# A change to a kernel

A Trainium2 kernel in raw Bass. Each change is traced through the code before it is run; then its result is given, and at the end why.

## The inputs

The reference program's inputs, by name, type and shape:

~~~text
x: float32 [2048, 256]
adj: float32 [2048, 2048]
L0_gnn_Wq: float32 [256, 2048]
L0_gnn_Wk: float32 [256, 2048]
L0_gnn_Wv: float32 [256, 2048]
L0_gnn_Wout: float32 [2048, 256]
L1_gnn_W1: float32 [256, 64]
L1_gnn_W2: float32 [64, 64]
L1_gnn_W3: float32 [256, 64]
L1_gnn_U1: float32 [2, 256, 256]
L1_gnn_U2: float32 [2, 256, 256]
L1_gnn_U3: float32 [2, 256, 256]
L1_gnn_gamma: float32 [256]
L1_gnn_beta: float32 [256]
L2_gnn_W: float32 [256, 256]
L2_gnn_b: float32 [256]
L3_gnn_weight: float32 [256, 256]
~~~

## The kernel

This version passes the check below. Parts that the changes do not touch are left out, as marked.

~~~python
from contextlib import ExitStack
import concourse.bass as bass
from concourse import mybir
F32 = mybir.dt.float32
F16 = mybir.dt.float16
BF16 = mybir.dt.bfloat16
I32 = mybir.dt.int32
U32 = mybir.dt.uint32
ALU = mybir.AluOpType
ACT = mybir.ActivationFunctionType
X = mybir.AxisListType.X
ABSMAX = bass.bass_isa.ReduceOp.absmax
# ... lines 13 to 15 left out
T = N // P
# ... lines 17 to 28 left out
X_SCALE = 1024.0
P_NUC = 0.9
ADJ_AHEAD = 4
G = 4
# ... lines 33 to 63 left out
def build(nc, a, out):
# ... lines 65 to 69 left out
    with g:
# ... lines 71 to 108 left out
        with ExitStack() as c:
# ... lines 110 to 116 left out
            with ExitStack() as c1:
# ... lines 118 to 123 left out
                QT, KT = sb(c1, "logit_q", [P, N]), sb(c1, "logit_k", [P, N])
                for step in range(2):
                    X_ = (Y, XA)[step]
                    phase(refresh, f"qk{step}", acc if step == 0 else XA, X_, ident, halfp, norm=row_stats if step == 0 else None,
                          logits=(w1, w2, w3, QT, KT), raw=[a["L1_gnn_" + w] for w in ("W1", "W2", "W3")], parts=Xp, rows=X_SCALE, first=3 * step)
# ... lines 129 to 371 left out
def attend(nc, sb, ps, sem, wout, bias_d, acc, ident, winv, sc, WH, WL, hT_hi, hT_lo, row_mask, later, row_stats):
# ... lines 373 to 386 left out
    with ExitStack() as c:
        VT = [sb(c, f"vT_{n}", [P, KC, N], F16) for n in ("hi", "lo")]
        QT = [sb(c, f"qT_{n}", [P, KC, N], F16) for n in ("hi", "lo")]
        KT = [sb(c, f"kT_{n}", [P, KC, N], F16) for n in ("hi", "lo")]
# ... lines 391 to 405 left out
        L = [ps(c, f"logits{n}", [P, 2 * BANK]) for n in range(2)]
# ... lines 407 to 421 left out
        with block:
# ... lines 423 to 479 left out
            def _(pe):
                def project(h, n, halves=(0, 1)):
# ... lines 482 to 518 left out
                    if n == 3 and 0 in halves:
                        pe.wait_ge(wo_hi_s, h + 1)
                        pe.wait_ge(wo_lo_s, h + 2)
                    if n in (0, 3):
                        for u in halves:
# ... lines 524 to 596 left out
            def _(s):
                def exp(i, par):
                    s.wait_ge(maxed, i + 1)
                    nc.scalar.activation(masked(par), nb(par), ACT.Exp, bias=minus[:, 0:1], scale=1.0)
                    nc.scalar.activation(E[par][:, :], E[par][:, :], ACT.Exp, bias=nb(par), scale=sc[:, 0:1],
                                         accum_out=ssum(par)).then_inc(exped, 1)
                    s.wait_ge(exped, i + 1)
                    s.wait_ge(lo_s, i + LO_FREE)
                    s.wait_ge(hi_turned, 16 * i + 16)
                    nc.scalar.activation(EH[:, :], E[par][:, :], ACT.Copy, scale=P_SCALE).then_inc(hi_s, 1)
# ... lines 607 to 618 left out
                def begin(h):
# ... lines 620 to 623 left out
                    if isinstance(h, int) and h == 0:
                        evacuate(h, 3)
                        exp(T * h, 0)
                    else:
                        exp(T * h, 0)
                        evacuate(h, 3)
                    exp(T * h + 1, 1)
                def items(h):
                    with s.Fori(0, T // 2 - 1) as j:
                        for par in range(2):
                            exp(T * h + 2 * j + par + 2, par)
# ... lines 635 to 640 left out
            def _(v):
# ... lines 642 to 663 left out
                def peak(i, t, par, half, link):
                    v.wait_ge(scores, 2 * i + half + 1)
                    if half == 0:
                        v.wait_ge(bias_par[par], 8 * (i - par) + 16)
                    link.note(nc.vector.tensor_copy(spare[:, half:half + 1], minus[:, :]))
                    cols = slice(half * 2 * BANK, (half + 1) * 2 * BANK)
                    return nc.vector.tensor_tensor_reduce(
                        E[par][:, cols], L[half][:, :], B[par][:, cols], 1.0, (small[:, par, 6:7], m0(par))[half],
                        ALU.add, ALU.max, (m0(par), m1(par))[half])
                def peaks(i, t, par, link):
                    peak(i, t, par, 0, link).then_inc(logits_read, 1)
                    v.wait_ge(logits_read, 2 * i + 1 + READS_FREE)
                    peak(i, t, par, 1, link).then_inc(logits_read, 1)
# ... lines 677 to 694 left out
                def evacuate(h, n, halves=(0, 1)):
# ... lines 696 to 701 left out
                    if n in (0, 3):
                        for u in halves:
# ... lines 704 to 1150 left out
def refresh(nc, sb, ps, sem, name, src, dst, ident, halfp, norm=None, weight=None, onto=None, logits=None,
# ... lines 1152 to 1157 left out
    turn = weight is not None or logits is not None
    with ExitStack() as c:
# ... lines 1160 to 1170 left out
        if logits is not None:
            w1, w2, w3, QT, KT = logits
# ... lines 1173 to 1175 left out
        with block:
# ... lines 1177 to 1198 left out
            if turn:
                @block.tensor
                def _(pe):
# ... lines 1202 to 1210 left out
                    def products(b):
# ... lines 1212 to 1220 left out
                        if logits is not None:
# ... lines 1222 to 1236 left out
                    if logits is not None:
# ... lines 1238 to 1267 left out
            def _(v):
                link = Chain(v, dve)
                def read(b):
# ... lines 1271 to 1278 left out
                    if logits is not None:
# ... lines 1280 to 1317 left out
                if logits is not None:
# ... lines 1319 to 1321 left out
def nucleus(nc, sb, ps, sem, name, QT, KT, parts, out, ident, diffusion, next_logits, tail, ahead):
    weights, at_d, scales, ident16, y, sc, Xp, Xf, Xb, step = diffusion
# ... lines 1324 to 1327 left out
    (scores, peaked, exped, masked_s, rs_s, tp_s, hi_s, rest_s, lo_s, prod_s, out_s, minus_made) = (
        sem(f"{name}_{s}") for s in ("scores", "peaked", "exped", "masked", "kept_inverse", "turned", "hi", "rest", "lo", "product",
                                     "out", "minus_made"))
    (asked, flagged, pchain) = (sem(f"{name}_{s}") for s in ("asked", "flagged", "pool_chain"))
    (aimed, summed, hi_used) = (sem(f"{name}_{s}") for s in ("aimed", "summed", "at_hi_used"))
    (c_tp, c_xt, c_prod, c_read, c_done) = (sem(f"{name}_{s}") for s in ("after_tp", "after_xT", "after_product", "after_read", "after"))
    w1, w2, w3 = next_logits
    w2x, w3x = w2[:, :, :].rearrange("p a n -> p (a n)"), w3[:, :, :, :].rearrange("p k a n -> p k (a n)")
    (tail_s, tail_asked, tail_powed) = (sem(f"{name}_tail_{s}") for s in ("stats", "asked", "powed"))
    gb, halfp, row_stats, y_rstd = tail
    wbuf, _, x_d, x_here, w2_here, x_mv, x_rstd, w2_d, b2_d = ahead
    (x_asked, x_chain) = (sem(f"{name}_x_{s}") for s in ("asked", "chain"))
    DONE = T - G
    C = CUTS[step]
    LAST = T - G
    RING = (4, 1)[step]
    with ExitStack() as c:
        e = sb(c, name + "_e", [P, 2, G, N + 8])
        junk = sb(c, name + "_junk", [P, N + 8])
        eight = sb(c, name + "_eight", [P, 8])
        listed, spare = sb(c, name + "_listed", [P, G, 8]), sb(c, name + "_spare", [P, G, 8])
        void = junk[:, 0:N].bitcast(BF16).rearrange("p (a n) -> p a n", a=2)
        PT = [sb(c, f"{name}_pT{n}", [P, T, P], F16) for n in ("hi", "lo")]
        minus16 = sb(c, name + "_minus", [P, P], BF16)
        nmax, Z = sb(c, name + "_nmax", [P, T]), sb(c, name + "_Z", [P, T])
        rs = sb(c, name + "_rs", [P, T])
        small = sb(c, name + "_small", [P, 12, G])
        top, kept = sb(c, name + "_top", [P, G, 8]), sb(c, name + "_kept", [P, G, 8])
        pre = sb(c, name + "_prefix", [P, G, 8])
        one = sb(c, name + "_one", [P, 8])
        und, undT = sb(c, name + "_und", [P, 32]), sb(c, name + "_undT", [P, 32])
        cell = sb(c, name + "_cell", [1, 8])
        ask, got = sb(c, name + "_ask", [P, 2 * G]), sb(c, name + "_got", [P, 2 * G])
        if step:
            y_stats = sb(c, name + "_y_stats", [P, T - G, 6])
        flag = sb(c, name + "_flag", [P, 2 * G], I32)
        bounds = [sb(c, f"{name}_bounds{n}", [P, 2, 2, G]) for n in range(2)]
        point = [sb(c, f"{name}_point{n}", [P, 3, G]) for n in range(2)]
        above = [sb(c, f"{name}_above{n}", [P, G]) for n in range(2)]
        below = [sb(c, f"{name}_below{n}", [P, G]) for n in range(2)]
        left_out = sb(c, name + "_left_out", [P, 2, G])
        thr = [sb(c, f"{name}_thr{n}", [P, G]) for n in range(2)]
        goal = [sb(c, f"{name}_goal{n}", [P, G]) for n in range(2)]
        los, his = ([sb(c, f"{name}_{w}{n}", [P, G]) for n in range(2)] for w in ("lo", "hi"))
        side = sb(c, name + "_side", [P, 2, G])
        aside = [PT[n][:, :, :].rearrange("p a b -> p (a b)") for n in range(2)]
        minus_t, half_t, excess, signs = (sb(c, f"{name}_{w}", [P, G]) for w in ("minus_t", "half_t", "excess", "signs"))
        gap, work = sb(c, name + "_gap", [P, 2, G]), sb(c, name + "_work", [P, 4, G])
        FACTORS = (2, 3)[step]
        U = sb(c, name + "_u", [P, len(weights), KC, D])
        AH, AL = sb(c, name + "_at_hi", [P, T, P], F16), sb(c, name + "_at_lo", [P, T, P], F16)
        rsc = sb(c, name + "_rsc", [P, 2, T])
        xs, xT = sb(c, name + "_xs", [P, RING, 2, D]), sb(c, name + "_xsT", [P, FACTORS * D])
        cT = xT if step == 0 else sb(c, name + "_afterT", [P, D])
        AFTER = (((), range(0, 4), range(4, 6)), (range(0, 4), range(4, 8), range(8, 12)))[step]
        L = [ps(c, f"{name}_l{n}", [P, N]) for n in range(2)]
        TP = [L[1][:, n * BANK:(n + 1) * BANK] for n in range(2)]
        SP = L[1][:, 3 * BANK:4 * BANK]
        PR = [L[1][:, 2 * BANK:2 * BANK + D], SP[:, 0:D]]
        SUMS = [SP, L[1][:, 2 * BANK:3 * BANK]]
        WEIGHTED = TP[1][:, D:2 * D]
        BY_SUMS = (1, 3)[step]
        DIFFUSED = ((10, 13, T), (5, 9, 13))[step]
        b_, M, R, tstar, top8, done, x_, y_, z_, Gt, t_, short = (small[:, k, :] for k in range(12))
        def scores_in(i):
            return L[i % 2 if i < G else 0]
        block = nc.Block()
        with block:
            @block.sync
            def _(sp):
                for n, u in enumerate(weights):
                    sp.dma_start(U[:, n, :, :], u.rearrange("(k p) d -> p k d", p=P)).then_inc(u_loaded, 16)
                for t in range(T):
                    if t:
                        sp.wait_ge(hi_used, t)
                    sp.dma_start(AH[:, :, :].rearrange("p m n -> p (m n)"), at_d[t, :, 0:N]).then_inc(hi_loaded, 16)
                    if t:
                        sp.wait_ge(s_prod, len(jobs) * t)
                    sp.dma_start(AL[:, :, :].rearrange("p m n -> p (m n)"), at_d[t, :, N:2 * N]).then_inc(lo_loaded, 16)
                if step:
                    sp.dma_start(wbuf[:, :].rearrange("p (k n) -> p k n", k=KC), w2_d.rearrange("(k p) n -> p k n", p=P)).then_inc(w2_here, 16)
                    sp.dma_start(gb[0:1, 1, :], b2_d.rearrange("(a d) -> a d", a=1)).then_inc(w2_here, 16)
                    for b in range(DONE // 4):
                        sp.wait_ge(c_done, 4 * (b + 1))
                        sp.dma_start(out[:, 4 * b:4 * b + 4, :], x_d[:, 4 * b:4 * b + 4, :]).then_inc(x_here[b], 16)
                    sp.wait_ge(w2_here, 32)
                    for b in range(DONE // 4):
                        sp.wait_ge(x_here[b], 16)
            @block.tensor
            def _(pe):
                def product_hi(t, n):
                    rows = jobs[n][0]
                    if n == 0:
                        pe.wait_ge(hi_loaded, 16 * t + 16)
                        for g in range(3):
                            if t == DIFFUSED[g]:
                                pe.wait_ge(out_s, G * (g + 1))
                    for m in range(T):
                        for part in rows:
                            last = nc.tensor.matmul(SUMS[t % 2][:, n * D:(n + 1) * D], AH[:, m, :], part[:, m, :],
                                                    start=(m == 0 and part is rows[0]), stop=False)
                    if n == len(jobs) - 1:
                        last.then_inc(hi_used, 1)
                def product_lo(t, n):
                    rows = jobs[n][0]
                    if n == 0:
                        pe.wait_ge(lo_loaded, 16 * t + 16)
                    o = SUMS[t % 2][:, n * D:(n + 1) * D]
                    for m in range(T):
                        nc.tensor.matmul(o, AL[:, m, :], rows[0][:, m, :], start=False, stop=False)
                    for part in rows:
                        last = nc.tensor.matmul(o, ident16[:, :], part[:, t, :], start=False, stop=(part is rows[1]))
                    last.then_inc(s_prod, 1)
                def sums_first(t):
                    product_hi(t, 0)
                    if step:
                        product_lo(t, 0)
                def sums_second(t):
                    if step:
                        product_hi(t, 1)
                    product_lo(t, step)
                def turn_sums(t):
                    pe.wait_ge(xs_s, 2 * t + 2)
                    if t:
                        pe.wait_ge(y_s, t)
                    for n in range(2):
                        for k in range(KC):
                            last = nc.tensor.transpose(TP[0][:, n * D + k * P:n * D + (k + 1) * P], xs[:, t % RING, n, k * P:(k + 1) * P], ident[:, :])
                    for k in range(KC if FACTORS == 3 else 0):
                        last = nc.tensor.transpose(TP[1][:, k * P:(k + 1) * P], out[:, t, k * P:(k + 1) * P], ident[:, :])
                    last.then_inc(s_tp, 1)
                def weigh(t):
                    pe.wait_ge(s_xt, (FACTORS - 1) * (t + 1))
                    if t == 0:
                        pe.wait_ge(u_loaded, 16 * len(weights))
                    for n in range(FACTORS):
                        for k in range(KC):
                            nc.tensor.matmul(WEIGHTED, xT[:, n * D + k * P:n * D + (k + 1) * P], U[:, n, k, :],
                                             start=(n == k == 0), stop=False)
                    nc.tensor.matmul(WEIGHTED, ident[:, :], y[:, t, :], start=False, stop=True).then_inc(weighted, 1)
                def diffuse(tiles, follows):
                    for t in tiles:
                        sums_first(t)
                        if follows:
                            turn_sums(t - 1)
                        sums_second(t)
                        if follows:
                            weigh(t - 1)
                        follows = True
                def diffused(t):
                    turn_sums(t)
                    weigh(t)
                def logits(g, k):
                    i = G * g + k
                    if g or k >= 2:
                        pe.wait_ge(exped, i if g else i - 1)
                    for b in range(4):
                        last = nc.tensor.matmul(scores_in(i)[:, b * BANK:(b + 1) * BANK], QT[:, i * P:(i + 1) * P], KT[:, b * BANK:(b + 1) * BANK],
                                                start=True, stop=True)
                    last.then_inc(scores, 1)
                def multiply(g, k):
                    i = G * g + k
                    pe.wait_ge(masked_s, i + 1)
                    def tokens(q, m):
                        return in_order(e[:, g % 2, k, 0:N])[:, (4 * q + m) // 2, (4 * q + m) % 2, :]
                    def turn(q):
                        if 4 * i + q:
                            pe.wait_ge(hi_s, 4 * i + q)
                        for m in range(4):
                            last = nc.tensor.transpose(TP[0][:, m * P:(m + 1) * P], tokens(q, m), ident[:, :])
                        last.then_inc(tp_s, 1)
                    def rest(q):
                        if 4 * i + q:
                            pe.wait_ge(lo_s, 4 * i + q)
                        for m in range(4):
                            nc.tensor.matmul(TP[1][:, m * P:(m + 1) * P], tokens(q, m), ident[:, :], is_transpose=True,
                                             start=(m == 0), stop=False)
                        pe.wait_ge(hi_s, 4 * i + q + 1)
                        nc.tensor.matmul(TP[1], minus16[:, :], PT[0][:, 4 * q:4 * q + 4, :].rearrange("p a b -> p (a b)"),
                                         start=False, stop=True).then_inc(rest_s, 1)
                    def times(q):
                        pe.wait_ge(lo_s, 4 * i + q + 1)
                        for m in range(4 * q, 4 * q + 4):
                            for x, y in ((0, 0), (0, 1), (1, 0)):
                                last = nc.tensor.matmul(PR[k % 2], PT[x][:, m, :], parts[y][:, m, :],
                                                        start=(m == 0 and x == y == 0), stop=(m == T - 1 and x == 1))
                        return last
                    if i == 0:
                        pe.wait_ge(minus_made, 1)
                    if k == 0 and g:
                        pe.wait_ge(c_done, sum(len(AFTER[n]) for n in range(g)))
                    if k == 0:
                        pe.wait_ge(y_s, DIFFUSED[g])
                    if i >= 2:
                        pe.wait_ge(out_s, i - 1)
                    turn(0)
                    rest(0)
                    turn(1)
                    rest(1)
                    times(0)
                    turn(2)
                    rest(2)
                    times(1)
                    turn(3)
                    rest(3)
                    times(2)
                    times(3).then_inc(prod_s, 1)
                def after(n):
                    tiles = (2 * n, 2 * n + 1) if step == 0 else (n,)
                    pe.wait_ge(out_s, tiles[-1] + 1)
                    if n:
                        pe.wait_ge(c_done, n)
                    for k in range(KC):
                        for m, t in enumerate(tiles):
                            o = (k * len(tiles) + m) * P
                            last = nc.tensor.transpose(TP[0][:, o:o + P], out[:, t, k * P:(k + 1) * P], ident[:, :])
                    last.then_inc(c_tp, 1)
                    pe.wait_ge(c_xt, n + 1)
                    if step:
                        for k in range(KC):
                            nc.tensor.matmul(TP[1][:, 0:D], cT[:, k * P:(k + 1) * P], U[:, 3, k, :], start=(k == 0), stop=False)
                        nc.tensor.matmul(TP[1][:, 0:D], ident[:, :], y[:, n, :], start=False, stop=True).then_inc(c_prod, 1)
                        return
                    for o, w in ((TP[1][0:64, 0:D], w1[:, :, :]), (TP[1][:, D:2 * D], w3x)):
                        for k in range(KC):
                            last = nc.tensor.matmul(o, w[:, k, :], cT[:, k * D:(k + 1) * D], start=(k == 0), stop=(k == 1))
                    last.then_inc(c_prod, 1)
                    pe.wait_ge(c_read, 2 * n + 1)
                    nc.tensor.matmul(TP[0][:, 0:D], w2x, QT[0:64, n * D:(n + 1) * D], start=True, stop=True).then_inc(c_prod, 1)
                def last_tiles():
                    def turn(k, q):
                        i = LAST + k
                        if q == 0:
                            pe.wait_ge(masked_s, i + 1)
                        if k:
                            pe.wait_ge(lo_s, 4 * (i - 1) + q + 1)
                        else:
                            pe.wait_ge(exped, T)
                        for m in range(4):
                            last = nc.tensor.transpose(L[0][:, q * BANK + m * P:q * BANK + (m + 1) * P],
                                                       in_order(e[:, 1, k, 0:N])[:, (4 * q + m) // 2, (4 * q + m) % 2, :], ident[:, :])
                        last.then_inc(tp_s, 1)
                    for q in range(4):
                        turn(0, q)
                    pe.wait_ge(y_s, T)
                    for k in range(G):
                        i = LAST + k
                        pe.wait_ge(out_s, i - 1)
                        for q in range(4):
                            pe.wait_ge(lo_s, 4 * i + q + 1)
                            for m in range(4 * q, 4 * q + 4):
                                for x, y in ((0, 0), (0, 1), (1, 0)):
                                    last = nc.tensor.matmul(PR[k % 2], PT[x][:, m, :], parts[y][:, m, :],
                                                            start=(m == 0 and x == y == 0), stop=(m == T - 1 and x == 1))
                            if q == 3:
                                last.then_inc(prod_s, 1)
                            if k + 1 < G:
                                turn(k + 1, q)
                        if step and k:
                            after(i - 1)
                    if step:
                        after(T - 1)
                for k in range(G):
                    logits(0, k)
                BESIDE = (range(0, 1), range(1, 2), range(2, 3), range(3, DIFFUSED[0]))
                for k in range(G):
                    logits(1, k)
                    diffuse(BESIDE[k], k > 0)
                diffused(DIFFUSED[0] - 1)
                logits(2, 0)
                for k in range(G):
                    multiply(0, k)
                    if k + 1 < G:
                        logits(2, k + 1)
                diffuse(range(DIFFUSED[0], DIFFUSED[1]), False)
                diffused(DIFFUSED[1] - 1)
                for n in AFTER[0]:
                    after(n)
                logits(3, 0)
                for k in range(G):
                    multiply(1, k)
                    if k + 1 < G:
                        logits(3, k + 1)
                diffuse(range(DIFFUSED[1], DIFFUSED[2]), False)
                diffused(DIFFUSED[2] - 1)
                for n in AFTER[1]:
                    after(n)
                for k in range(G):
                    multiply(2, k)
                if DIFFUSED[2] < T:
                    diffuse(range(DIFFUSED[2], T), False)
                    diffused(T - 1)
                for n in AFTER[2]:
                    after(n)
                last_tiles()
            @block.scalar
            def _(s):
                def rows_of(t):
                    if t == 0:
                        s.wait_ge(rsc_s, 2)
                    if step == 0 and t >= RING:
                        s.wait_ge(rest_cut, 2 * (t - RING + 1))
                    s.wait_ge(s_prod, len(jobs) * (t + 1))
                    for n in range(2):
                        o = (n if step else 0) * D
                        nc.scalar.activation(xs[:, t % RING, n, :], SUMS[t % 2][:, o:o + D], ACT.Copy, scale=rsc[:, n, t:t + 1]).then_inc(xs_s, 1)
                    if step == 0:
                        s.wait_ge(xs_s, 2 * t + 2)
                        for n, part in enumerate((Xf, Xb)):
                            nc.scalar.activation(part[0][:, t, :], xs[:, t % RING, n, :], ACT.Copy,
                                                 scale=X_SCALE if n == 0 else sc[:, 6:7]).then_inc(parts_s, 1)
                def turned_rows(t):
                    s.wait_ge(s_tp, t + 1)
                    nc.scalar.activation(xT[:, 0:2 * D], TP[0], ACT.Copy).then_inc(s_xt, 1)
                    if FACTORS == 3:
                        nc.scalar.activation(xT[:, 2 * D:3 * D], TP[1][:, 0:D], ACT.Copy).then_inc(s_xt, 1)
                def weighted_rows(t):
                    s.wait_ge(weighted, t + 1)
                    nc.scalar.activation(y[:, t, :], WEIGHTED, ACT.Copy).then_inc(y_s, 1)
                def results(tiles, follows):
                    for t in tiles:
                        if follows:
                            turned_rows(t - 1)
                        rows_of(t)
                        if follows:
                            weighted_rows(t - 1)
                        follows = True
                def last_result(t):
                    turned_rows(t)
                    weighted_rows(t)
                def exp(g, k):
                    i = G * g + k
                    s.wait_ge(peaked, i + 1)
                    nc.scalar.activation(e[:, g % 2, k, 0:N], scores_in(i)[:, :], ACT.Exp, bias=nmax[:, i:i + 1], scale=1.0,
                                         accum_out=Z[:, i:i + 1]).then_inc(exped, 1)
                def sums(g, n):
                    before = 2 * G * (BY_SUMS * (g - 1) + n)
                    s.wait_ge(exped, G * g + G)
                    s.wait_ge(aimed, BY_SUMS * (g - 1) + n + 1)
                    for k in range(G):
                        tile = e[:, g % 2, k, 0:N]
                        for x, (rule, to) in enumerate(((ACT.Relu, excess), (ACT.Sign, signs))):
                            done = before + 2 * k + x
                            if done > 1:
                                s.wait_ge(summed, done - 1)
                            nc.scalar.activation(aside[x], tile, rule, bias=minus_t[:, k:k + 1], scale=1.0, accum_out=to[:, k:k + 1]).then_inc(summed, 1)
                    s.wait_ge(summed, before + 2 * G)
                def halves(g, k):
                    i = G * g + k
                    for q in range(4):
                        to = [PT[x][:, 4 * q:4 * q + 4, :].rearrange("p a b -> p (a b)") for x in range(2)]
                        s.wait_ge(tp_s, 4 * i + q + 1)
                        nc.scalar.activation(to[0], TP[0], ACT.Copy, scale=P_SCALE).then_inc(hi_s, 1)
                        s.wait_ge(rest_s, 4 * i + q + 1)
                        nc.scalar.activation(to[1], TP[1], ACT.Copy, scale=P_SCALE).then_inc(lo_s, 1)
                def product(g, k):
                    i = G * g + k
                    s.wait_ge(rs_s, i + 1)
                    s.wait_ge(prod_s, i + 1)
                    nc.scalar.activation(out[:, i, :], PR[k % 2], ACT.Copy, scale=rs[:, i:i + 1]).then_inc(out_s, 1)
                def after(n):
                    s.wait_ge(c_tp, n + 1)
                    if step:
                        nc.scalar.activation(cT[:, :], TP[0][:, 0:D], ACT.Copy).then_inc(c_xt, 1)
                        s.wait_ge(c_prod, n + 1)
                        nc.scalar.activation(y[:, n, :], TP[1][:, 0:D], ACT.Copy).then_inc(c_done, 1)
                        return
                    nc.scalar.activation(cT[:, :], TP[0], ACT.Copy).then_inc(c_xt, 1)
                    s.wait_ge(c_prod, 2 * n + 1)
                    nc.scalar.activation(QT[0:64, n * D:(n + 1) * D], TP[1][0:64, 0:D], ACT.Copy).then_inc(c_read, 1)
                    nc.scalar.activation(in_order(KT[:, :])[:, n:n + 1, :, :], TP[1][:, D:2 * D].rearrange("d (c q p) -> d c q p", q=2, p=P),
                                         ACT.Copy).then_inc(c_read, 1)
                    s.wait_ge(c_prod, 2 * n + 2)
                    nc.scalar.activation(QT[:, n * D:(n + 1) * D], TP[0][:, 0:D], ACT.Copy).then_inc(c_done, 1)
                def last_halves(k):
                    i = LAST + k
                    for q in range(4):
                        s.wait_ge(tp_s, 4 * i + q + 1)
                        nc.scalar.activation(PT[0][:, 4 * q:4 * q + 4, :].rearrange("p a b -> p (a b)"), L[0][:, q * BANK:(q + 1) * BANK], ACT.Copy,
                                             scale=P_SCALE).then_inc(hi_s, 1)
                for k in range(G):
                    exp(0, k)
                BESIDE = (range(0, 1), range(1, 2), range(2, 3), range(3, G if step else DIFFUSED[0]))
                for k in range(G):
                    exp(1, k)
                    results(BESIDE[k], k > 0)
                if step:
                    sums(1, 0)
                    results(range(G, G + 1), True)
                    sums(1, 1)
                last_result(DIFFUSED[0] - 1)
                if step:
                    sums(1, 2)
                for k in range(G):
                    halves(0, k)
                    exp(2, k)
                    product(0, k)
                if step:
                    for n in range(BY_SUMS):
                        sums(2, n)
                        results(range(DIFFUSED[0] + n, DIFFUSED[0] + n + 1), n > 0)
                    results(range(DIFFUSED[0] + BY_SUMS, DIFFUSED[1]), True)
                else:
                    results(range(DIFFUSED[0], DIFFUSED[1]), False)
                last_result(DIFFUSED[1] - 1)
                for n in AFTER[0]:
                    after(n)
                for k in range(G):
                    halves(1, k)
                    exp(3, k)
                    product(1, k)
                if step:
                    for n in range(BY_SUMS):
                        sums(3, n)
                        results(range(DIFFUSED[1] + n, DIFFUSED[1] + n + 1), n > 0)
                    results(range(DIFFUSED[1] + BY_SUMS, DIFFUSED[2]), True)
                else:
                    results(range(DIFFUSED[1], DIFFUSED[2]), False)
                last_result(DIFFUSED[2] - 1)
                for n in AFTER[1]:
                    after(n)
                for k in range(G):
                    halves(2, k)
                    product(2, k)
                if DIFFUSED[2] < T:
                    results(range(DIFFUSED[2], T), False)
                    last_result(T - 1)
                for n in AFTER[2]:
                    after(n)
                last_halves(0)
                for k in range(G):
                    if k + 1 < G:
                        last_halves(k + 1)
                    product(3, k)
                    if step and k:
                        after(LAST + k - 1)
                if step:
                    after(T - 1)
            @block.gpsimd
            def _(pl):
                link = Chain(pl, pchain)
                def spread(n):
                    pl.wait_ge(asked, n)
                    link(nc.gpsimd.partition_all_reduce(got[:, :], ask[:, :], P, ABSMAX))
                    nc.gpsimd.tensor_copy(flag[:, :], got[:, :]).then_inc(flagged, 1)
                for n in range((9, 4)[step]):
                    spread(n + 1)
                if step:
                    pl.wait_ge(tail_asked, 1)
                    nc.gpsimd.tensor_tensor(y_rstd[:, 0:DONE], y_rstd[:, 0:DONE], halfp[:, 0:DONE], ALU.pow).then_inc(tail_powed, 1)
                    pl.wait_ge(x_asked, 1)
                    nc.gpsimd.tensor_tensor(x_rstd[:, 0:4], x_rstd[:, 0:4], halfp[:, 0:4], ALU.pow).then_inc(tail_powed, 1)
            @block.vector
            def _(v):
                left = v.alloc_register(name + "_left")
                def link(ins):
                    v.drain()
                def together(*instructions):
                    v.drain()
                def peak(g, k):
                    i = G * g + k
                    v.wait_ge(scores, i + 1)
                    nc.vector.tensor_reduce(nmax[:, i:i + 1], scores_in(i)[:, :], X, ALU.max, negate=True).then_inc(peaked, 1)
                def mass(g, k, compare, bound, to):
# ... lines 1792 to 1856 left out
                def rest_parts(*tiles):
                    for t in tiles:
                        v.wait_ge(parts_s, 2 * t + 2)
                        for r, part in enumerate((Xf, Xb)):
                            nc.vector.scalar_tensor_tensor(out=part[1][:, t, :], in0=xs[:, t % RING, r, :], scalar=X_SCALE if r == 0 else sc[:, 6:7],
                                                           in1=part[0][:, t, :], op0=ALU.mult, op1=ALU.subtract).then_inc(rest_cut, 1)
# ... lines 1863 to 1961 left out
                ALL, FIRST, SECOND = slice(0, G), slice(0, 2), slice(2, G)
                def resolve(g, n):
                    answered(n)
                    load(G)
                    with v.If(v.snap(left) > 0):
                        for k in range(G):
                            load(k)
                            retry(g, slice(k, k + 1))
                def mask(g, ks):
                    for k in range(ks.start, ks.stop):
                        nc.vector.scalar_tensor_tensor(out=e[:, g % 2, k, 0:N], in0=e[:, g % 2, k, 0:N], scalar=tstar[:, k:k + 1],
                                                       in1=e[:, g % 2, k, 0:N], op0=ALU.is_ge, op1=ALU.mult, accum_out=rs[:, G * g + k:G * g + k + 1])
                    v.drain()
                def exceeds(g, ks):
                    kept_sum = rs[:, G * g + ks.start:G * g + ks.stop]
                    link(nc.vector.tensor_tensor(x_[:, ks], kept_sum, goal[g % 2][:, ks], ALU.subtract))
                    link(nc.vector.tensor_tensor(x_[:, ks], x_[:, ks], tstar[:, ks], ALU.is_ge))
                    ask_any(x_[:, ks])
                def release(g, n, ks):
                    answered(n)
                    load(0)
                    with v.If(v.snap(left) > 0):
                        copies(ks)
                        rounds(ks)
                        any_row(x_[:, ks], 1)
                        load(1)
                        lists(*range(ks.start, ks.stop))
                        for k in range(ks.start, ks.stop):
                            first_of_ties(g, k)
                            v.drain()
                    nc.vector.memset(z_[:, ks], 0.0).then_inc(masked_s, ks.stop - ks.start)
                    v.wait_ge(masked_s, G * g + ks.stop)
                    inverse(g, ks)
                def look(g, behind={}):
                    look_tiles(g, ALL, behind)
                    if step == 0:
                        nc.vector.tensor_copy(ask[:, 0:G], z_)
                        ask_any(z_, G)
                        return
                    settle(g, ALL)
                    copies(ALL)
                    rounds(ALL)
                    nc.vector.tensor_copy(ask[:, 0:G], z_)
                    nc.vector.tensor_copy(ask[:, G:2 * G], x_).then_inc(asked, 1)
# ... lines 2006 to 2018 left out
                    for q in range(4):
                        v.wait_ge(hi_s, 4 * i + q + 1)
                        nc.vector.scalar_tensor_tensor(out=PT[1][:, 4 * q:4 * q + 4, :].rearrange("p a b -> p (a b)"),
                                                       in0=L[0][:, q * BANK:(q + 1) * BANK], scalar=P_SCALE,
                                                       in1=PT[0][:, 4 * q:4 * q + 4, :].rearrange("p a b -> p (a b)"),
                                                       op0=ALU.mult, op1=ALU.subtract).then_inc(lo_s, 1)
                nc.vector.tensor_scalar(rsc[:, 0, :], scales[:, 0, :], 1.0 / (X_SCALE * A_SCALE), None, ALU.mult).then_inc(rsc_s, 1)
                nc.vector.tensor_scalar(rsc[:, 1, :], scales[:, 1, :], 1.0 / (X_SCALE * A_SCALE) if step == 0 else sc[:, 7:8],
                                        1.0 if step == 0 else 1.0 / A_SCALE, ALU.mult, ALU.mult).then_inc(rsc_s, 1)
                nc.vector.tensor_scalar(minus16[:, :], ident[:, :], -1.0 / P_SCALE, None, ALU.mult).then_inc(minus_made, 1)
                nc.vector.memset(one[:, :], 1.0)
                for n in range(8):
                    nc.vector.memset(eight[:, n:n + 1], float(n))
                nc.vector.memset(ask[:, :], 0.0)
                nc.vector.memset(e[:, :, :, N:N + 8], -1.0)
                link(nc.vector.memset(und[:, :], 0.0))
                peak(0, 0)
                peak(0, 1)
                begin(0, range(0, 1))
                masses(0, range(0, 1))
                peak(0, 2)
                begin(0, range(1, 2))
                masses(0, range(1, 2))
                peak(0, 3)
                begin(0, range(2, 4))
                masses(0, range(2, 4))
                update(0, 0)
                if step == 0:
                    peak(1, 0)
                    cut(0, 1)
                    peak(1, 1)
                    rest_parts(0)
                    cut(0, 2)
                    peak(1, 2)
                    rest_parts(1)
                    cut(0, 3)
                    peak(1, 3)
                    rest_parts(2, 3)
                    look(0)
                    rest_parts(4, 5)
                    begin(1, range(G))
                    cut(1, 0)
                    rest_parts(6, 7)
                    resolve(0, 1)
                    mask(0, ALL)
                    exceeds(0, ALL)
                    rest_parts(8)
                    cut(1, 1)
                    release(0, 2, ALL)
                    rest_parts(9)
                    cut(1, 2)
                    peak(2, 0)
                    cut(1, 3)
                    peak(2, 1)
                    look(1, {1: lambda: peak(2, 2), 3: lambda: peak(2, 3)})
                    begin(2, range(G))
                    cut(2, 0)
                    rest_parts(10)
                    resolve(1, 3)
                    mask(1, ALL)
                    rest_parts(11)
                    exceeds(1, ALL)
                    cut(2, 1)
                    rest_parts(12)
                    release(1, 4, ALL)
                    cut(2, 2)
                    peak(3, 0)
                    cut(2, 3)
                    peak(3, 1)
                    look(2, {1: lambda: peak(3, 2), 3: lambda: peak(3, 3)})
                    begin(3, range(G))
                    cut(3, 0)
                    rest_parts(13)
                    resolve(2, 5)
                    mask(2, ALL)
                    rest_parts(14)
                    exceeds(2, ALL)
                    cut(3, 1)
                    rest_parts(15)
                    release(2, 6, ALL)
                    cut(3, 2)
                    cut(3, 3)
                    look(3)
                    resolve(3, 7)
                    mask(3, FIRST)
                    exceeds(3, FIRST)
                    mask(3, SECOND)
                    release(3, 8, FIRST)
                    exceeds(3, SECOND)
                    release(3, 9, SECOND)
                else:
                    def start_sums(g):
                        begin(g, range(G))
                        aim(g)
                    def next_sums(g, n):
                        update_from_sums(g, n)
                        aim(g)
                    cut(0, 1)
                    peak(1, 0)
                    cut(0, 2)
                    peak(1, 1)
                    cut(0, 3)
                    peak(1, 2)
                    cut(0, 4)
                    peak(1, 3)
                    cut(0, 5)
                    start_sums(1)
                    cut(0, 6)
                    look(0, {1: lambda: next_sums(1, 0)})
                    next_sums(1, 1)
                    keep(0, 1)
                    update_from_sums(1, 2)
                    peak(2, 0)
                    cut(1, 3)
                    peak(2, 1)
                    cut(1, 4)
                    peak(2, 2)
                    cut(1, 5)
                    peak(2, 3)
                    masses(1, range(0, 2))
                    start_sums(2)
                    masses(1, range(2, 4))
                    update(1, 6)
                    look(1, {2: lambda: next_sums(2, 0)})
                    next_sums(2, 1)
                    keep(1, 2)
                    update_from_sums(2, 2)
                    peak(3, 0)
                    cut(2, 3)
                    peak(3, 1)
                    cut(2, 4)
                    peak(3, 2)
                    cut(2, 5)
                    peak(3, 3)
# ... lines 2153 to 2156 left out
                    look(2, {2: lambda: next_sums(3, 0)})
# ... lines 2158 to 2162 left out
                    look(3)
# ... lines 2164 to 2218 left out
~~~

## The check

Each version is built for the chip and then run in the instruction-level simulator with its race detector on. The run must end, and the outputs must be finite and agree with the reference within bounds. A version can fail by a data race, a semaphore race, a deadlock, NaN or inf, wrong values, a read of memory that it has not written, or a refusal by the build. The simulator fills memory that was never written with NaN and refuses most reads of bytes that still belong to an earlier tile. The race detector takes semaphore waits and drains, with what follows from them, as order. Queue order serves between TensorE's matmuls and transposes, except in the row-tile case below; on another engine it does not order a compute instruction's write after an earlier compute instruction's read, whatever the distance. It also counts as data races, when nothing orders them, two engines on one PSUM bank and 32-partition quadrant, reads included; two matmuls from different row tiles of one tiling mode into one bank and quadrant; and two Pool instructions in which different Q7 cores both read or both write the same 16 partitions, the cores being counted from each operand's start partition. A wait on an engine's compute instruction covers its earlier compute instructions. Most reads of SBUF or PSUM bytes last written under another tensor's name are refused, padding included.

## Change 1, to the kernel above

~~~diff
--- before.py
+++ after.py
@@ -1485,7 +1485,7 @@
                         last = nc.tensor.matmul(scores_in(i)[:, b * BANK:(b + 1) * BANK], QT[:, i * P:(i + 1) * P], KT[:, b * BANK:(b + 1) * BANK],
                                                 start=True, stop=True)
                     last.then_inc(scores, 1)
-                def multiply(g, k):
+                def multiply(g, k, amid=False):
                     i = G * g + k
                     pe.wait_ge(masked_s, i + 1)
                     def tokens(q, m):
@@ -1526,6 +1526,8 @@
                     rest(1)
                     times(0)
                     turn(2)
+                    if amid:
+                        logits(g + 2, k + 1)
                     rest(2)
                     times(1)
                     turn(3)
@@ -1596,18 +1598,18 @@
                 diffused(DIFFUSED[0] - 1)
                 logits(2, 0)
                 for k in range(G):
-                    multiply(0, k)
-                    if k + 1 < G:
-                        logits(2, k + 1)
+                    multiply(0, k, amid=0 < k < G - 1)
+                    if k == 0:
+                        logits(2, 1)
                 diffuse(range(DIFFUSED[0], DIFFUSED[1]), False)
                 diffused(DIFFUSED[1] - 1)
                 for n in AFTER[0]:
                     after(n)
                 logits(3, 0)
                 for k in range(G):
-                    multiply(1, k)
-                    if k + 1 < G:
-                        logits(3, k + 1)
+                    multiply(1, k, amid=0 < k < G - 1)
+                    if k == 0:
+                        logits(3, 1)
                 diffuse(range(DIFFUSED[1], DIFFUSED[2]), False)
                 diffused(DIFFUSED[2] - 1)
                 for n in AFTER[1]:
@@ -1672,9 +1674,11 @@
                                 s.wait_ge(summed, done - 1)
                             nc.scalar.activation(aside[x], tile, rule, bias=minus_t[:, k:k + 1], scale=1.0, accum_out=to[:, k:k + 1]).then_inc(summed, 1)
                     s.wait_ge(summed, before + 2 * G)
-                def halves(g, k):
+                def halves(g, k, amid=False):
                     i = G * g + k
                     for q in range(4):
+                        if q == 2 and amid:
+                            exp(g + 2, k)
                         to = [PT[x][:, 4 * q:4 * q + 4, :].rearrange("p a b -> p (a b)") for x in range(2)]
                         s.wait_ge(tp_s, 4 * i + q + 1)
                         nc.scalar.activation(to[0], TP[0], ACT.Copy, scale=P_SCALE).then_inc(hi_s, 1)
@@ -1719,8 +1723,9 @@
                 if step:
                     sums(1, 2)
                 for k in range(G):
-                    halves(0, k)
-                    exp(2, k)
+                    halves(0, k, amid=k > 0)
+                    if k == 0:
+                        exp(2, 0)
                     product(0, k)
                 if step:
                     for n in range(BY_SUMS):
@@ -1733,8 +1738,9 @@
                 for n in AFTER[0]:
                     after(n)
                 for k in range(G):
-                    halves(1, k)
-                    exp(3, k)
+                    halves(1, k, amid=k > 0)
+                    if k == 0:
+                        exp(3, 0)
                     product(1, k)
                 if step:
                     for n in range(BY_SUMS):
~~~

### Trace

1. The hunks in order.
 - `multiply(g, k, amid=False)`: signature only.
 - Inside `multiply`, after `turn(2)`: `if amid: logits(g + 2, k + 1)`. It touches `L[0]` (all four banks), semaphores `exped` and `scores`, and operands `QT`, `KT`.
 - PE loops for groups 0 and 1: `amid` holds for k = 1, 2. Standalone `logits(2, 1)` and `logits(3, 1)` stay after k = 0; the ones for tiles 2 and 3 move inside k = 1 and k = 2.
 - `halves(g, k, amid=False)`: before q = 2, `exp(g + 2, k)`. It touches `e[:, g % 2, k, 0:N]`, `Z`, `peaked`, `exped` and `L[0]`.
 - ACT loops for groups 0 and 1: `amid` holds for k = 1, 2, 3; `exp(2, 0)` and `exp(3, 0)` stay after `halves`.

2. Are counts and issue orders on PE kept? For group 0, PE now issues logits(2,0), multiply(0,0), logits(2,1), multiply(0,1) holding logits(2,2), multiply(0,2) holding logits(2,3), multiply(0,3). The tiles are i = 8, 9, 10, 11, each once and in order. `scores` reaches 9, 10, 11, 12 as before. Group 1 gives i = 12 to 15 the same way. Nothing is lost or doubled.

3. Are ACT's counts kept? ACT issues halves(0,0), exp(2,0), product(0,0); then q = 0, 1 of halves(0,1), exp(2,1), q = 2, 3, product(0,1); and likewise for k = 2 and 3. `exped` reaches 9, 10, 11, 12. `hi_s` and `lo_s` still go up by 4 per tile. The totals match.

4. Can the new nesting deadlock at k = 1, group 0 (i = 1)? PE's `logits(2, 2)` has i = 10 and runs `pe.wait_ge(exped, 10)`. The tenth increment is exp(2,1), issued by ACT after q = 1 of halves(0,1). Those quarters need `tp_s` 5 and 6 and `rest_s` 5 and 6, and PE issues turn(0), rest(0), turn(1), rest(1) before turn(2).
 exp(2,1) itself waits `peaked` 10, from peak(2,1), which waits `scores` 10 from logits(2,1), issued before multiply(0,1). The vector queue at step 0 reaches `peak(2, 1)` after `release(0, 2, ALL)`, `rest_parts(9)` and cuts of group 1. `rest_parts(9)` waits `parts_s` 20; tile 9's were raised by `rows_of(9)`, before `last_result(DIFFUSED[0] - 1)`, as DIFFUSED[0] is 10. The bodies of `cut` and `look_tiles` are left out, but no printed line makes them wait for something later. No cycle shows here.

5. What follows exp(2,1)? ACT waits `tp_s` 7 for q = 2, given by turn(2), which PE issued before its logits. ACT then raises `hi_s` to 7; PE's rest(2) waits `lo_s` 6 (already given at q = 1) and `hi_s` 7. It goes on. The last amid case on ACT, exp(2,3) in halves(0,3), waits `peaked` 12, which needs `scores` 12 from logits(2,3) inside multiply(0,2). This is already issued, so PE needs no call inside multiply(0,3). No deadlock.

6. Do PSUM banks clash? logits(2,2) writes `L[0]`; the turns use `TP`, in `L[1]`, and `PR` sits in `L[1]` banks 2 and 3. Overwriting `L[0]` needs exp(2,1)'s read to be finished, and `pe.wait_ge(exped, i)` with i = 10 gives that. peak(2,1) came before it through `peaked`. The accumulation open in `PR[1]` from times(0) is in another bank, so a `start=True` in `L[0]` leaves its bits alone: the Trainium skill's PSUM page limits the clearing to the output's own bank and quadrants. PSUM closes.

7. Who still needs the SBUF bytes that the moved exp overwrites? `exp(g + 2, k)` writes `e[:, (g + 2) % 2, k, 0:N]`, which is `e[:, g % 2, k, 0:N]`. With g = 0, k = 1 that is `e[:, 0, 1, 0:N]`. multiply(0,1) reads its tokens with `in_order(e[:, g % 2, k, 0:N])[:, (4 * q + m) // 2, (4 * q + m) % 2, :]`, also from `e[:, 0, 1, 0:N]`. The body of `in_order` is left out, but its argument is that same slice. Each q covers four of the sixteen token blocks, so turn(2), rest(2), turn(3) and rest(3) read the rest of the row after the point where exp(2,1) is now issued.

8. Is there an order between turn(2) and exp(2,1)? What exp(2,1) has seen on ACT is:
 - `s.wait_ge(rest_s, 4 * i + q + 1)` at q = 1, value 6, posted by rest(1). It covers PE up to rest(1), which is before turn(2).
 - `s.wait_ge(peaked, 10)`, through peak(2,1) to logits(2,1), earlier still on PE.
 The wait that would cover turn(2) is `tp_s` 7, which ACT takes only after exp(2,1). From the other side, turn(2) waits `hi_s` 4i + 2 = 6, which is q = 1's first copy and precedes exp(2,1). Before turn(2) PE also waits `lo_s` 5 in times(0), earlier again. So the transposes of turn(2) read `e[:, 0, 1, ...]` while ACT may write the same bytes, with no chain in either direction. ACT and PE are separate queues; the Trainium skill's overview says that engines run in parallel and synchronize only through semaphores. This is an SBUF data race.

9. Could the bytes differ because of the double-buffered group index? Buffers are `[P, 2, G, N + 8]`; groups 0 and 2 share index 0, groups 1 and 3 share index 1. k is the same number in `halves(g, k)` and `exp(g + 2, k)`. The activation writes all N columns, so quarter 2 is included. The earlier placement put exp(2,k) after q = 3, where `rest_s` 4i + 4 covers every token read. That protection is what the move gives up.

10. What of the later quarters? After logits(2,2) PE has seen `exped` 10, so rest(2), turn(3) and rest(3) are ordered after exp(2,1). They read tile 9's exponentials in place of tile 1's masked ones. For q = 2, the residual would be tile 9 minus the high half taken from what turn(2) read; for q = 3 all tokens are tile 9's. These values are finite, since the exponentials are biased by the negated row maximum, but output rows of tile 1 are wrong on every schedule. For k = 3 PE has no inner logits, so turn(2), rest(2), turn(3) and rest(3) have a different set of waits; turn(3) needs `hi_s` 4i + 3, posted after exp(2,3), and again reads replaced data. Group 1 repeats the fault with `e[:, 1, k]`.

11. Weighing. Counts, PSUM use and progress all hold. Two consequences come from the one misplaced overwrite: turn(2) of tile 1 against exp(2,1) with no order, and certain wrong data for quarters 2 and 3. The missing order does not depend on timing and is met during the run, in the first nucleus, while the value comparison comes only after the run ends. The forecast is that the race detector reports a data race on the `e` tensor between the PE transpose and the ACT exponential; wrong values stand second.

Verdict before the run: it fails with a data race (chance of passing: 2 in 100).

### Result

The version failed with a data race.

~~~text
RaceCondition: Single-core race (core 0)
WRITE(nuc0_e) without proper synchronization with prior op READ(nuc0_e) which is PE instruction #13375, but this WRITE is only synchronized with PE instructions through #13362.
Prior Instruction I-6232 :  PE Matmult wait:S[nuc0_hi]>=6 out=[dt.float32@nuc0_l1_set:[[2048, 128], [1, 128]]] in=[dt.float32@ident_set:[[128, 128], [1, 128]], dt.float32@nuc0_e_set+2060:[[16448, 128], [8, 128]]] start_tensor_calc=True stop_tensor_calc=True is_transpose=True tile_size=(128, 128) tile_position=(0, 0) 
Current Instruction I-8263 : ACT Activation wait:S[nuc0_peaked]>=10 out=[dt.float32@nuc0_e_set+2056:[[16448, 128], [1, 2048]], dt.float32@nuc0_Z_set+9:[[16, 128], [1, 1]]] in=[dt.float32@nuc0_l0_set:[[2048, 128], [1, 2048]], dt.float32@nuc0_nmax_set+9:[[16, 128], [1, 1]], 1, 0] func=ActivationFunctionType.Exp  update:S[nuc0_exped]++1
~~~

## Trying a fix

Steps 7 and 8 found it: PE #13375 is turn(2)'s transpose of tile 1, waiting nuc0_hi 6; I-8263 is exp(2, 1), waiting nuc0_peaked 10. ACT has seen PE only through #13362. Both groups need an exponential whose row the preceding tile's PE reads have already released.

~~~diff
--- before.py
+++ after.py
@@ -1528,5 +1528,5 @@
                     turn(2)
                     if amid:
-                        logits(g + 2, k + 1)
+                        logits(g + 2, k)
                     rest(2)
                     times(1)
@@ -1599,5 +1599,5 @@
                 logits(2, 0)
                 for k in range(G):
-                    multiply(0, k, amid=0 < k < G - 1)
+                    multiply(0, k, amid=k > 1)
                     if k == 0:
                         logits(2, 1)
@@ -1608,5 +1608,5 @@
                 logits(3, 0)
                 for k in range(G):
-                    multiply(1, k, amid=0 < k < G - 1)
+                    multiply(1, k, amid=k > 1)
                     if k == 0:
                         logits(3, 1)
@@ -1679,5 +1679,5 @@
                     for q in range(4):
                         if q == 2 and amid:
-                            exp(g + 2, k)
+                            exp(g + 2, k - 1)
                         to = [PT[x][:, 4 * q:4 * q + 4, :].rearrange("p a b -> p (a b)") for x in range(2)]
                         s.wait_ge(tp_s, 4 * i + q + 1)
@@ -1724,7 +1724,7 @@
                     sums(1, 2)
                 for k in range(G):
-                    halves(0, k, amid=k > 0)
-                    if k == 0:
-                        exp(2, 0)
+                    halves(0, k, amid=k > 1)
+                    if k in (0, G - 1):
+                        exp(2, k)
                     product(0, k)
                 if step:
@@ -1739,7 +1739,7 @@
                     after(n)
                 for k in range(G):
-                    halves(1, k, amid=k > 0)
-                    if k == 0:
-                        exp(3, 0)
+                    halves(1, k, amid=k > 1)
+                    if k in (0, G - 1):
+                        exp(3, k)
                     product(1, k)
                 if step:
~~~

Each nested exp now writes row k - 1, whose last PE read is covered by the rest_s wait at q = 3 of the previous halves. Exponentials 0 and 3 follow their own halves. The risk is a deadlock: logits(2, 2) waits exped 10, raised amid halves(0, 2), and logits(2, 3) waits 11, raised amid halves(0, 3). Both exponentials depend only on logits issued earlier. Every count keeps its order and total, so passing is likely. Chance of passing: 92 in 100.

The patched version passed the check.

The pass confirms `exp(g + 2, k - 1)` and the moved logits in both groups together; neither group was run alone, nor was the version run on a chip. The patch cures the fault. It gives up the nesting at k = 1 and puts `exp(2, 3)` and `exp(3, 3)` back behind their halves, where the kernel had them. The exponentials of rows 1 and 2 stay nested, but in the next tile's halves, so in ACT's queue they come later than in the kernel, where change 1 had them earlier. The forecast's "depend only on logits issued earlier" is false: `s.wait_ge(peaked, i + 1)` also waits for Vector's `peak`, whose queue holds calls with left-out bodies.

## Why change 1 failed

The deciding rule comes from the check: only semaphore waits and drains, with what follows from them, order one engine's overwrite after another engine's read. Before the change the last `rest_s` wait of `halves` stood between the two for every tile.

A chip would meet the fault too: the engines synchronize only through semaphores, by the Trainium skill's overview, and by the code `rest(2)`, `turn(3)` and `rest(3)` always read tile 9's exponentials for tile 1.

The trace in hindsight. The forecast of a data race was right. Step 8 decided it: it names `rest_s` 6 and `peaked` 10 as what ACT has seen, and `turn(2)` as the uncovered reader. Steps 7 and 9 hold as well. The result settles the doubt about order for tile 1; the same fault for k = 2, 3 and for group 1 was not reached. The wrong values of step 10 were not reached either; the patched version does not have them, since each exponential follows all four quarters of the tile whose row it refills. Step 4 rested partly on the left-out bodies of `cut` and `look_tiles`, and step 7 on `in_order`.

To carry over. When an instruction that refills a buffer is moved into the loop that still drains it, list which reads the waits already taken cover at the new place, and check whether later trips of that loop read the same slice.
